# A change to a kernel

A Trainium2 kernel in raw Bass. Each change is traced through the code before it is run; then its result is given, and at the end why.

## The inputs

The reference program's inputs, by name, type and shape:

~~~text
L0_attn_a_x: float32 [16, 256, 256]
L0_attn_a_Wq: float32 [256, 256]
L0_attn_a_Wk: float32 [256, 256]
L0_attn_a_Wv: float32 [256, 256]
L0_attn_a_Wo: float32 [256, 256]
L0_attn_b_Wq: float32 [16, 256]
L0_attn_b_Wk: float32 [16, 256]
L0_attn_b_Wog: float32 [256, 256]
L0_attn_b_Wig: float32 [256, 256]
L0_attn_b_g_weight: float32 [256]
L0_ffn_gate_cp: float32 [2033]
L0_ffn_up_cp: float32 [2033]
L0_ffn_down_cp: float32 [2033]
~~~

## The kernel

This version passes the check below. Parts that the changes do not touch are left out, as marked.

~~~python
from contextlib import ExitStack
import numpy as np
import concourse.bass as bass
from concourse import mybir
ACT = mybir.ActivationFunctionType
ALU = mybir.AluOpType
AX = mybir.AxisListType
F32 = mybir.dt.float32
F32R = mybir.dt.float32r
BF16 = mybir.dt.bfloat16
P = 128
B = 16
S = 256
D = 256
NT = B * S // P
TB = S // P
CT = D // P
H = 16
DK = D // H
HH = 8
NP = H // 2
EPS = 1e-5
NEG = -3.0e38
INTER = 1024
MT = INTER // P
# ... lines 26 to 32 left out
NB = 14
FSTEP = P + 1
# ... lines 35 to 39 left out
GR = 112
AM = 3 * P
GROW = 2.0 ** 60
BIG = 3.0e38
LEAD = 2
# ... lines 45 to 50 stand in the diff
PR = HH // 2
class Signals:
    pass
def spline_rows(m):
    return 64 * (np.arange(P) // 8) + 8 * m + 1 + np.arange(P) % 8
def spline_features():
# ... lines 57 to 66 left out
    rows = np.arange(n) // D
    base = 127 * (rows // 64) + 2 * (rows % 64) - FRONT
# ... lines 69 to 84 left out
        at = 2 * NB
# ... lines 86 to 104 left out
def decay_starts():
    w = np.zeros((GR, 2, S), np.float32)
    for g, ref in ((0, 64), (1, 192), (2, 128)):
        r = slice(KG * g, KG * g + KG)
# ... lines 109 to 113 left out
def build(nc, x, a_wq, a_wk, a_wv, a_wo, b_wq, b_wk, b_wog, b_wig, g_weight, cpw_in, psi_in, feat_in, mom_in,
          starts, out):
    outer = ExitStack()
    with outer:
        def sb(name, shape, dt, where=outer):
            return where.enter_context(nc.sbuf_tensor(name, shape, dt))
# ... lines 120 to 123 left out
        bank = [outer.enter_context(nc.psum_tensor(f"bank{n}", [P, 512], F32)) for n in range(4)]
        pair_a = outer.enter_context(nc.psum_tensor("pair_a", [P, 2, 512], F32))
        pair_b = outer.enter_context(nc.psum_tensor("pair_b", [P, 2, 512], F32))
        bank_t, bank_p, bank_o, bank_y = bank
        prep_bank = [pair_a[:, 0], pair_a[:, 1], pair_b[:, 0], bank_y, bank_y, bank_o, bank_y]
        factor_bank = (bank_y, bank_t)
        max_bank = (bank_t, bank_p)
# ... lines 131 to 137 stand in the diff
        wqk_hi = sb("wqk_hi", [P, 2, CT, GR], F32R)
        wqk_lo = sb("wqk_lo", [P, 2, CT, GR], F32R)
        st = sb("st", [P, 2, TB, 6], F32)
        mv = sb("mv", [P, 2, TB, 2], F32)
# ... lines 142 to 157 left out
        frs = sb("frs", [P, 2 * TB], F32)
        fnegm = sb("fnegm", [P, 2 * TB], F32)
        fnmr = sb("fnmr", [P, 2 * TB], F32)
        spline = sb("spline", [P, 3 * MT, D], F32)
# ... lines 162 to 167 stand in the diff
        psi = flat[:, 14 * D:14 * D + MT * NF * WIN].rearrange("p (m f w) -> p m f w", m=MT, f=NF)
        wdn = flat[:, 14 * D:14 * D + 8 * WDN].rearrange("p (q h d) -> p q h d", q=4, h=CT)
        with ExitStack() as at:
            stack = sb("stack", [P, 2, 2, PR, 2, S], F32R, at)
# ... lines 172 to 178 left out
            xT_hi = sb("xT_hi", [P, 2, CT, S], F32R, at)
            xT_lo = sb("xT_lo", [P, 2, CT, S], F32R, at)
            stage = sb("stage", [P, 2, 4, S], F32R, at)
            wo = sb("wo_hi", [P, CT, D], F32R, at), sb("wo_lo", [P, CT, D], F32R, at)
            V = sb("V", [P, 2, TB, H, 32], F32, at)
            mx = sb("mx", [P, 2, 2, PR, 3], F32, at)
            mx2 = sb("mx2", [P, 2, TB, HH], F32, at)
            mrow = sb("mrow", [HH, 2, 2, S], F32R, at)
            prob = sb("prob", [P, 4, 2, 3 * P], F32, at)
            oT = sb("oT", [P, 2, 2, S], F32, at)
            rden = sb("rden", [P, 2, TB, HH], F32, at)
            att = sb("att", [P, TB, D], F32, at)
            attT_hi = sb("attT_hi", [P, CT, S], F32R, at)
            attT_lo = sb("attT_lo", [P, CT, S], F32R, at)
        with ExitStack() as ft:
            stk = sb("stk", [P, 2, MT, 2 * S], F32R, ft)
            xr = sb("xr", [P, 2 * TB, D], F32, ft)
            fs = sb("fs", [P, 2, 3, 2 * S], F32R, ft)
            gact = sb("gact", [P, 2, 2 * S], F32, ft)
# ... lines 198 to 223 left out
        fx = nc.dram_tensor("fx", [2, 3 * FROWS + P, 2 * S], F32, kind="Internal").ap()
# ... lines 225 to 232 left out
        s_ct, s_ce = sem("factors_turned"), sem("factors_stored")
# ... lines 234 to 236 left out
        s_const = sem("constants_made")
# ... lines 238 to 241 left out
        def counted(name, n):
            s = sem(name)
            per[s.name] = n
            return s
        a_bn, a_mv, a_ve = counted("a_bn", 2), counted("a_mv", 2), counted("a_ve", 1)
        a_xn = counted("a_xn", 2)
# ... lines 248 to 265 stand in the diff
        by_pe = [a_xT, a_qkp, a_vp, a_sp, a_mT, a_stp, a_pv, a_ot, a_atT, a_y]
        N_STACK = 6
        a_stk = [counted(f"a_stk{h}", 16 * N_STACK) for h in range(2)]
        a_md = [counted(f"a_md{h}", 64) for h in range(2)]
        passed_dve, passed_pool = sem("passed_dve"), sem("passed_pool")
        passed_act, passed_sp = sem("passed_act"), sem("passed_sp")
        s_out = sem("out_stored")
        def ffn_semaphores():
            f = Signals()
            def own(n, count):
                return counted(f"f_{n}", count)
# ... lines 277 to 289 left out
            f.ld = [[own(f"ld{u}{half}", 4 * MT) for half in range(2)] for u in range(2)]
# ... lines 291 to 312 left out
        def lead(eng, owned):
            for s in owned:
                eng.sem_inc(s, LEAD * per[s.name])
        def upto(s, b, k):
            return per[s.name] * (b + LEAD) + k
# ... lines 318 to 360 left out
        def stack_rows(eng, u, h, r):
            for a in range(2):
                src = slice(HALF * a, HALF * a + HALF)
                rows = slice(HALF * a + DK * r, HALF * a + DK * r + DK)
                slots = slice(2 * r, 2 * r + 2) if r < 2 else slice(0, 4, 3)
                to, of = stack[rows, u, h].bitcast(F32), stage[src, h, slots, :].bitcast(F32)
                if r < 2:
                    to, of = to.rearrange("p i k s -> p i (k s)"), of.rearrange("p k s -> p (k s)")
                eng.dma_start(to, of).then_inc(a_stk[h], 16)
        def max_row(eng, u, h, a, n):
# ... lines 371 to 376 stand in the diff
        @block.sync
        def _(sp):
            sp.dma_start(X[:, 0:TB, :], x_t[:, 0:TB, :]).then_inc(s_x[0], 16)
            load_weight(sp, 0)
            load_weight(sp, 2)
            sp.dma_start(X[:, TB:2 * TB, :], x_t[:, TB:2 * TB, :]).then_inc(s_x[1], 16)
            load_weight(sp, 3)
            sp.dma_start(X[:, 2 * TB:4 * TB, :], x_t[:, 2 * TB:4 * TB, :]).then_inc(s_x[2], 16)
            lead(sp, a_stk + a_md + f_.sp)
            def stack_half(b, u, h):
                sp.wait_ge(a_qkh, upto(a_qkh, b, h + 1))
                sp.sem_inc(passed_sp, 1)
                sp.wait_ge(a_qkl, upto(a_qkl, b, h + 1))
                sp.sem_inc(passed_sp, 1)
# ... lines 391 to 393 left out
            def max_rows(b, u, h):
                sp.wait_ge(a_ml, upto(a_ml, b, h + 1))
# ... lines 396 to 400 left out
            for b in range(2):
                if b:
                    sp.wait_ge(s_stack, 3)
                for h in range(2):
                    if b and h:
                        sp.wait_ge(a_ml, upto(a_ml, 0, 1))
                        for n in range(2):
                            max_row(sp, 0, 0, 0, n)
                    sp.wait_ge(a_qkh, upto(a_qkh, b, h + 1))
                    sp.wait_ge(a_qkl, upto(a_qkl, b, h + 1))
# ... lines 411 to 419 left out
                sp.dma_start(wdx[INTER:INTER + 1], wdn[0:1, 0, 0, 0:D]).then_inc(s_wdx, 16)
            def load_down(groups):
                sp.wait_ge(s_wdx, 32)
                for k in groups:
# ... lines 424 to 429 stand in the diff
                max_rows(b, u, 1)
                if b == 4:
                    sp.wait_ge(s_c, 24)
                    sp.dma_start(feat.rearrange("p r c -> p (r c)"), feat_in).then_inc(s_feat, 16)
# ... lines 434 to 444 left out
                if not nxt:
                    sp.wait_ge(s_zeros, 32)
                    sp.wait_ge(a_stp, upto(a_stp, B - 2, NP))
# ... lines 448 to 459 left out
            def ffn(base, store, first):
# ... lines 461 to 464 left out
                def write_x(g, u):
                    sp.wait_ge(f_.xl, upto(f_.xl, base + g, CT))
                    for half in range(2):
                        sp.sem_inc(passed_sp, 1)
                        sp.wait_ge(f_.ld[u][half], upto(f_.ld[u][half], base + g - 2 - u, 8 * MT))
# ... lines 470 to 474 left out
                def read(g, u, half):
                    sp.wait_ge(f_.xw, upto(f_.xw, base + g, 64))
                    sp.wait_ge(f_.mw, upto(f_.mw, base + g, 32))
                    sp.sem_inc(passed_sp, 1)
                    sp.wait_ge(f_.upp, upto(f_.upp, base + g - 2, MT // 2 * (half + 1)))
                    for m in range(MT // 2 * half, MT // 2 * (half + 1)):
                        at = 2 + KG * m
                        rows = fx[u, at:at + 9 * FSTEP, :].rearrange("(r q) t -> r q t", q=FSTEP)[:, 0:NB, :]
                        sp.dma_start(stk[0:NFX, u, m, :].bitcast(F32), rows).then_inc(f_.ld[u][half], 16)
# ... lines 484 to 497 left out
            def store(g):
                sp.wait_ge(f_.res, upto(f_.res, g + PAIRS, 2))
                sp.dma_start(out_t[:, bass.ds(2 * TB * g, 2 * TB), :],
                             X[:, bass.ds(2 * TB * g, 2 * TB), :]).then_inc(s_out, 16)
            def load_gla_constants():
                sp.wait_ge(a_res, upto(a_res, B - 1, 1))
# ... lines 504 to 509 left out
            sp.wait_ge(a_stp, upto(a_stp, B - 1, NP))
# ... lines 511 to 519 left out
            for half in range(2):
                f2_read(1, 1, half)
            f2_write_x(2, 0)
            run_f2(sp)
            for h in range(2):
                sp.wait_ge(f_.res, upto(f_.res, 2 * PAIRS - 1, h + 1))
                tok = slice(TB * (B - 2 + h), TB * (B - 1 + h))
                sp.dma_start(out_t[:, tok, :], X[:, tok, :]).then_inc(s_out, 16)
            sp.wait_ge(s_out, 16 * (PAIRS + 1))
        @block.gpsimd
        def _(pool):
            pool.memset(ident[:, :], 0.0).then_inc(s_ident, 1)
            pool.wait_ge(s_ident, 1)
            pool.affine_select(out=ident[:, :], in_=ident[:, :], compare_op=ALU.not_equal, fill=1.0, base=0,
                               pattern=[[-1, P]], channel_multiplier=1).then_inc(s_ident, 1)
            pool.wait_ge(s_ident, 2)
            pool.tensor_copy(ident16[:, :], ident[:, :]).then_inc(s_ident, 1)
            pool.memset(half_neg[:, :], -0.5).then_inc(s_const, 1)
            lead(pool, by_pool + f_.pool + g_.pool)
            def ones_rows(u, a):
                rows = slice(HALF * a + 2 * DK, HALF * a + HALF)
                pool.memset(stack[rows, u, :, :, 1].bitcast(F32), 1.0).then_inc(s_stack, 1)
                pool.wait_ge(s_stack, 2 * u + a)
            def rstd(b, u):
                pool.wait_ge(a_ve, upto(a_ve, b, 1))
                pool.tensor_tensor(rs[:, u, :], ve[:, u, :], half_neg[:, 0:TB], ALU.pow).then_inc(a_rs, 1)
            def mask(b, p):
                pool.wait_ge(a_e, upto(a_e, b, p + 1))
                pool.sem_inc(passed_pool, 1)
# ... lines 549 to 554 stand in the diff
                    pool.wait_ge(s_cp, 32)
                    pool.wait_ge(s_prep_ps, 7)
                else:
                    pool.wait_ge(s_c, n)
                if k < 4:
                    m = slice(2 * k, 2 * k + 2)
                    pool.tensor_tensor(prod[:, m], psi[:, m], cpw[:, w, m].rearrange("p m (o k) -> p m o k", o=1)
                                       .to_broadcast([P, 2, NF, WIN]), ALU.mult).then_inc(s_c, 1)
                elif k < 6:
                    m = slice(4 * (k - 4), 4 * (k - 4) + 4)
# ... lines 565 to 568 left out
                else:
                    dst = cx[:, w, :, 0].bitcast(F32) if w < 2 else cd[:, :, :]
                    pool.tensor_tensor(dst, prod[:, :, :, 0], prod[:, :, :, 2], ALU.add).then_inc(s_c, 1)
# ... lines 572 to 575 left out
            pool.wait_ge(s_const, 1)
            ones_rows(0, 1)
            rstd(0, 0)
            pool.memset(quarter[:, :], 0.25).then_inc(s_const, 1)
# ... lines 580 to 600 stand in the diff
                        low_factors(p - 4)
                    if p == 4 and nxt3:
                        rstd(b + 3, 1 - u)
                    if p == 4 and nxt2 and not nxt3:
# ... lines 605 to 644 left out
            def g_residual(n):
                pool.wait_ge(g_.mu, upto(g_.mu, n, 1))
                pool.sem_inc(passed_pool, 1)
# ... lines 648 to 677 left out
            pool.wait_ge(a_res, upto(a_res, B - 1, 1))
            pool.memset(causal01[:, :], 1.0).then_inc(s_gc, 1)
            pool.wait_ge(s_gc, 1)
            for at in (0, 2 * P):
                pool.affine_select(out=causal01[:, at:at + P], in_=causal01[:, at:at + P], compare_op=ALU.is_ge,
                                   fill=0.0, base=0, pattern=[[1, P]], channel_multiplier=-1).then_inc(s_gc, 1)
# ... lines 684 to 689 left out
        def _(pe):
            lead(pe, by_pe + f_.pe + g_.pe)
            def turn_weight(n):
                if n == 3:
                    pe.wait_ge(s_w, 16 * 5)
                    pe.wait_ge(a_v, upto(a_v, 0, 1))
                if n in (4, 6):
                    pe.wait_ge(s_prep_lo, n if n == 4 else 5)
                if n == 5:
                    pe.wait_ge(a_qkl, upto(a_qkl, 1, 2))
                if n < 6:
                    dst = prep_bank[n][:, :].rearrange("p (c o) -> p c o", c=CT)
# ... lines 702 to 710 left out
            def keep_clock(n, dst=bank_y):
                for _ in range(n):
                    pe.matmul(dst[:, 0:P], ident16[:, :], ident16[:, :], start=True, stop=True)
            def turn_x(b, u):
                pe.wait_ge(a_xn, upto(a_xn, b, 2))
                for c in range(CT):
                    for t in range(TB):
                        i = pe.transpose(bank_t[:, S * c + P * t:S * c + P * t + P], xn[:, t, P * c:P * c + P], ident[:, :])
                i.then_inc(a_xT, 1)
            def proj_qk(b, u, h, dst=bank_p):
                for n, w in enumerate((wq, wk)):
                    for c in range(CT):
                        cols = slice(P * h, P * h + P)
                        i = mm3(pe, dst[:, S * n:S * n + S], w[0][:, c, cols], w[1][:, c, cols],
                                xT_hi[:, u, c, :], xT_lo[:, u, c, :], c == 0, c == CT - 1)
                i.then_inc(a_qkp, 1)
            def proj_v(b, u):
                for t in range(TB):
                    for c in range(CT):
                        tok = slice(P * t, P * t + P)
                        i = mm3(pe, bank_y[:, D * t:D * t + D], xT_hi[:, u, c, tok], xT_lo[:, u, c, tok],
                                wv[0][:, c, :], wv[1][:, c, :], c == 0, c == CT - 1)
                i.then_inc(a_vp, 1)
            def scores(b, u, p, both=False):
# ... lines 735 to 757 stand in the diff
                for t in range(TB):
                    i = pe.transpose(max_bank[h][0:HH, P * t:P * t + P], mx2[:, h, t, :], ident[:, :])
                i.then_inc(a_mT, 1)
            def shifted(b, u, p):
# ... lines 762 to 764 left out
                pe.wait_ge(a_e, upto(a_e, b, p))
                for t, at_col in ((1, 0), (0, S)):
                    for n in range(2):
                        rows = slice(HALF * n, HALF * n + K_ST)
                        i = pe.matmul(pair_a[:, n, at_col:at_col + S], stack[rows, u, h, p % PR, 1, P * t:P * t + P],
                                      stack[rows, u, h, p % PR, 0, :], start=True, stop=True,
                                      tile_position=(HALF * n, 0))
                i.then_inc(a_stp, 1)
            def weigh(b, u, p):
                pe.wait_ge(a_pm, upto(a_pm, b, p + 2))
                if p == 0:
                    pe.wait_ge(a_v, upto(a_v, b, 1))
                if p % 4 == 0:
                    pe.wait_ge(a_o, upto(a_o, b, p // 4))
                g = (p % 4) // 2
                for hd in range(4):
                    pe.matmul(bank_o[32 * hd:32 * hd + 32, S * g:S * g + S], V[:, u, 0, 2 * p + hd, :],
                              prob[:, p % 4 + hd // 2, hd % 2, P:3 * P], start=True, stop=False,
                              tile_position=(0, 32 * hd))
                for hd in range(4):
                    i = pe.matmul(bank_o[32 * hd:32 * hd + 32, S * g + P:S * g + S], V[:, u, 1, 2 * p + hd, :],
                                  prob[:, p % 4 + hd // 2, hd % 2, 0:P], start=False, stop=True,
                                  tile_position=(0, 32 * hd))
                i.then_inc(a_pv, 2)
            def turn_o(b, h):
                pe.wait_ge(a_o, upto(a_o, b, h + 1))
# ... lines 791 to 795 left out
            def turn_att(b):
                pe.wait_ge(a_at, upto(a_at, b, 2))
# ... lines 798 to 801 left out
            def proj_out(b):
                pe.wait_ge(a_atl, upto(a_atl, b, 1))
# ... lines 804 to 809 left out
            def turn_factors(n):
                w, half = divmod(n, 2)
# ... lines 812 to 815 left out
                i.then_inc(s_ct, 1)
            def turn_down(half):
                for k in range(4):
                    i = pe.transpose(factor_bank[half][0:NF, P * k:P * k + P], cd[:, 4 * half + k, :], ident[:, :])
                i.then_inc(s_ct, 1)
            def down_rows(n):
                half, c = divmod(n, 2)
# ... lines 823 to 825 left out
                for k in range(4):
                    i = pe.matmul(factor_bank[n % 2][:, P * k:P * k + P], feat[:, 4 * half + k, P * c:P * c + P],
                                  cdT[:, 4 * half + k, :], start=True, stop=True)
                i.then_inc(s_ct, 1)
            pe.wait_ge(s_ident, 3)
            keep_clock(40, pair_b[:, 1])
# ... lines 832 to 837 left out
            keep_clock(8, pair_b[:, 1])
            pe.wait_ge(s_prep_lo, 2)
            pe.wait_ge(a_xl, upto(a_xl, 0, 1))
            proj_qk(0, 0, 0)
            proj_qk(0, 0, 1, bank_o)
            pe.wait_ge(s_prep_lo, 3)
            proj_v(0, 0)
            turn_x(1, 1)
            keep_clock(16, pair_b[:, 1])
            turn_weight(3)
            keep_clock(8, pair_b[:, 1])
# ... lines 849 to 859 stand in the diff
            proj_qk(1, 1, 1, bank_o)
# ... lines 861 to 878 stand in the diff
                        if p == 1:
                            turn_weight(6)
                            pe.wait_ge(s_prep_lo, 6)
                        if p == 4:
                            pe.wait_ge(s_prep_lo, 7)
                    if 4 <= b < 9 and p in (0, 6):
                        if p == 0:
                            pe.wait_ge(a_at, upto(a_at, b - 1, 1))
                        else:
                            pe.wait_ge(a_ml, upto(a_ml, b + 1, 1))
# ... lines 889 to 904 left out
                    if p == 1:
                        pe.wait_ge(a_res, upto(a_res, b - 2, 1))
                        turn_max(b, 1)
                    if p == 1 and nxt2:
                        pe.wait_ge(a_ml, upto(a_ml, b, 1))
                        turn_x(b + 2, u)
                    if p == 2 and nxt and not nxt2:
                        pe.wait_ge(a_ml, upto(a_ml, b, 2))
                        f1_turn(0, 0, bank_t)
                    if p == 2 and prev:
                        pe.wait_ge(a_at, upto(a_at, b - 1, 1))
                        turn_o(b - 1, 1)
                    if p == 3:
                        if nxt2:
                            pe.wait_ge(a_xl, upto(a_xl, b + 2, 1))
                            pe.wait_ge(a_ml, upto(a_ml, b, 2))
                            pe.wait_ge(a_qkl, upto(a_qkl, b + 1, 2))
                            proj_qk(b + 2, u, 0)
                        if nxt and not nxt2:
                            pe.wait_ge(a_res, upto(a_res, b - 2, 1))
                            pe.wait_ge(a_qkl, upto(a_qkl, b + 1, 2))
                            f1_turn(0, 1, bank_p)
                            pe.wait_ge(f_.xl, upto(f_.xl, 0, 1))
                        if prev:
                            pe.wait_ge(a_ml, upto(a_ml, b, 2))
                            turn_att(b - 1)
                    if p == 4 and nxt:
                        pe.wait_ge(a_at, upto(a_at, b - 1, 2))
                        proj_v(b + 1, 1 - u)
                    if p == 5:
                        if nxt2:
                            pe.wait_ge(a_qkl, upto(a_qkl, b + 2, 1))
# ... lines 937 to 939 left out
                        if nxt:
                            pe.wait_ge(a_ml, upto(a_ml, b, 2))
                            pe.wait_ge(a_atl, upto(a_atl, b - 1, 1))
                            turn_max(b + 1, 0)
                    if p == 6:
                        if nxt:
                            pe.wait_ge(a_v, upto(a_v, b + 1, 1))
                        else:
                            pe.wait_ge(a_at, upto(a_at, b - 1, 2))
                        turn_o(b, 0)
                    if p == 7 and prev:
                        if nxt2:
                            pe.wait_ge(a_qkl, upto(a_qkl, b + 2, 2))
                        elif nxt:
                            pe.wait_ge(f_.ml, upto(f_.ml, 0, 1))
                        pe.wait_ge(a_res, upto(a_res, b - 2, 1))
                        proj_out(b - 1)
                    if not nxt:
                        if p == 0:
                            pe.wait_ge(a_mx, upto(a_mx, B - 1, NP))
                            pe.wait_ge(a_res, upto(a_res, B - 3, 1))
                        if p == 2:
                            pe.wait_ge(a_ml, upto(a_ml, b, 2))
# ... lines 963 to 972 left out
            def ffn(base, ahead, tail, first):
# ... lines 974 to 986 left out
                def down(g, m):
                    pe.wait_ge(f_.il, upto(f_.il, base + g, m + 1))
                    for t in range(2 * TB):
# ... lines 990 to 992 left out
                        dst = (bank_o, bank_y)[t // TB][:, D * (t % TB):D * (t % TB) + D]
# ... lines 994 to 1127 left out
            def last_attention(m):
                if m == 0:
                    pe.wait_ge(a_at, upto(a_at, B - 1, 1))
                    turn_o(B - 1, 1)
                    keep_clock(8, bank_t)
                if m == 1:
                    turn_att(B - 1)
                    pe.wait_ge(a_res, upto(a_res, B - 2, 1))
                    keep_clock(8, bank_p)
                if m == 2:
                    pe.wait_ge(a_res, upto(a_res, B - 2, 1))
# ... lines 1139 to 1141 left out
                if m == MT - 1:
                    pe.wait_ge(a_res, upto(a_res, B - 1, 1))
# ... lines 1144 to 1155 left out
        def _(act):
# ... lines 1157 to 1164 left out
            def high_weights(n):
                act.wait_ge(s_prep_ps, n + 1)
                if n < 6:
                    act.activation(prep_dst(n, 0), prep_bank[n][:, :].rearrange("p (c o) -> p c o", c=CT),
                                   ACT.Copy).then_inc(s_prep_hi, 1)
                    return
                turned = prep_bank[6][:, 0:4 * KG].rearrange("p (m k) -> p m k", k=KG)
                for g in GROUPS:
                    act.activation(wqk_hi[:, :, :, g:g + KG].rearrange("p n c k -> p (n c) k"), turned,
                                   ACT.Copy).then_inc(s_prep_hi, 1)
            def copy_xT(b, u, used=True):
# ... lines 1176 to 1178 left out
                act.activation(xT_hi[:, u], bank_t[:, :].rearrange("p (c t) -> p c t", c=CT),
                               ACT.Copy).then_inc(a_xh, 1)
            def copy_qk(b, h, used=True, src=bank_p):
                act.wait_ge(a_qkp, upto(a_qkp, b, h + 1))
                if used:
                    act.wait_ge(a_stk[h], upto(a_stk[h], b - 1, 16 * N_STACK))
                act.activation(stage[:, h, 0:4:3, :], src[:, :].rearrange("p (n t) -> p n t", n=2),
                               ACT.Copy).then_inc(a_qkh, 1)
            def copy_v(b, u):
                act.wait_ge(a_vp, upto(a_vp, b, 1))
                act.wait_ge(a_pv, upto(a_pv, b - 2, NP))
                act.activation(V[:, u, :, :, 0:DK], bank_y[:, :].rearrange("p (t h w) -> p t h w", t=TB, h=H),
                               ACT.Copy).then_inc(a_v, 1)
            def exps(b, p):
                act.wait_ge(a_stp, upto(a_stp, b, p + 1))
# ... lines 1194 to 1199 stand in the diff
                act.activation(oT[:, h], bank_o[:, :].rearrange("p (g t) -> p g t", g=2),
                               ACT.Copy).then_inc(a_o, 1)
            def copy_att(b):
                act.wait_ge(a_atT, upto(a_atT, b, 1))
                act.wait_ge(a_y, upto(a_y, b - 1, 1))
                act.activation(attT_hi[:, :, :], bank_t[:, :].rearrange("p (c t) -> p c t", c=CT),
                               ACT.Copy).then_inc(a_ath, 1)
            def high_factors(w):
                act.wait_ge(s_c, 8 * w + 8)
                act.activation(cx[:, w, :, 1], cx[:, w, :, 0].bitcast(F32), ACT.Copy).then_inc(s_ch, 1)
            def store_factors(n):
                w, half = divmod(n, 2)
                act.wait_ge(s_ct, n + 1)
                act.activation(cst[:, w, 4 * half:4 * half + 4, :],
                               factor_bank[n % 2][0:NFX, :].rearrange("p (m k) -> p m k", m=4), ACT.Copy).then_inc(s_ce, 1)
            def store_down(half):
                act.wait_ge(s_ct, 5 + half)
                act.activation(cdT[:, 4 * half:4 * half + 4, :],
                               factor_bank[half][0:NF, :].rearrange("p (m k) -> p m k", m=4),
                               ACT.Copy).then_inc(s_ce, 1)
            def spread_rows(n):
                half, c = divmod(n, 2)
                blocks = slice(4 * half, 4 * half + 4)
                act.wait_ge(s_ct, 7 + n)
                src = factor_bank[n % 2][:, :].rearrange("p (m k j) -> p m k j", m=4, j=8)
                for s in range(2):
                    dst = wdn[:, 1:4, c, 0:D].rearrange("p q (k m s) -> p m k q s", m=MT, s=2)
                    act.activation(dst[:, blocks, :, :, s], src[:, :, :, 4 * s:4 * s + 3], ACT.Copy)
                dst = wdn[:, 0, c, 1:D + 1].rearrange("p (k m s) -> p m k s", m=MT, s=2)
                act.activation(dst[:, blocks], src[:, :, :, 3::4], ACT.Copy).then_inc(s_wdn, 1)
                if n == 3:
                    act.wait_ge(s_wdn, 4)
                    act.activation(wdn[:, 0, :, 0:1], wdn[:, 0, :, D:D + 1], ACT.Copy).then_inc(s_wdn, 1)
            def high_down(n):
                act.wait_ge(s_wd, 256)
                rows = slice(2 * n, 2 * n + 2)
                act.activation(wd_hi[:, rows, :], wd_lo[:, rows, :].bitcast(F32), ACT.Copy).then_inc(s_wdh, 1)
            def high_stack(b, h):
                act.wait_ge(a_qkh, upto(a_qkh, b, h + 1))
                if b == 0 and h == 0:
                    act.wait_ge(s_ones, 1)
                if h == 0:
                    act.wait_ge(s_stack, 1 + 2 * b)
                stack_rows(act, b, h, 2)
# ... lines 1244 to 1247 left out
            copy_qk(0, 0, False)
            high_stack(0, 0)
            copy_qk(0, 1, False, bank_o)
            high_stack(0, 1)
            act.wait_ge(s_const, 4)
# ... lines 1253 to 1269 stand in the diff
                        high_factors(b - 1)
                    if 4 <= b < 9 and p in (0, 6):
                        if b < 6:
                            store_factors(2 * (b - 4) + p // 6)
# ... lines 1274 to 1277 left out
                    if b == 1 and p == 4:
                        act.wait_ge(s_mom, 16)
                        act.activation(mom_hi[:, :, :], mom[:, :, :], ACT.Copy).then_inc(s_momh, 1)
                    if p == 7 and nxt2 and not nxt3:
                        f1_normalise(0)
                    if nxt and not nxt2:
                        if p in (2, 3):
                            f1_high_x(0, p - 2, (bank_t, bank_p)[p - 2])
                        if p == 5:
                            f1_high_moments(0, bank_p)
                        if p in (6, 7):
                            f1_normalise(1, range(TB * (p - 6), TB * (p - 5)))
                    if not nxt:
                        if p == 7:
                            act.activation(silu_first[:, :], quarter[:, :], ACT.Silu)
                        if p in (1, 6):
                            for c in range(CT):
                                f1_high_x(1 + p // 4, c, pair_b[:, c, :])
                        if p == 3:
                            f1_high_moments(1, pair_b[:, 0, :])
# ... lines 1298 to 1316 left out
            def ffn(base, ahead, tail, first):
                def normalise4(g, tiles=range(2 * TB)):
                    act.wait_ge(f_.mr, upto(f_.mr, base + g, 1))
                    act.wait_ge(f_.xT, upto(f_.xT, base + g - 1, CT))
                    act.sem_inc(passed_act, 1)
# ... lines 1322 to 1324 left out
                def high_x(g, c, src):
                    act.wait_ge(f_.xT, upto(f_.xT, base + g, c + 1))
                    act.wait_ge(f_.xw, upto(f_.xw, base + g - 1, 64))
                    act.activation(fs[:, 0, c, :], src[:, :], ACT.Copy).then_inc(f_.xh, 1)
                def high_moments(g, src):
                    act.wait_ge(f_.mp, upto(f_.mp, base + g, 1))
                    act.wait_ge(f_.mw, upto(f_.mw, base + g - 1, 32))
                    act.activation(fs[:, 0, CT, :], src[:, :], ACT.Copy).then_inc(f_.mh, 1)
                def silu(g, m):
                    act.wait_ge(f_.gp, upto(f_.gp, base + g, m + 1))
                    act.wait_ge(f_.up, upto(f_.up, base + g, m - 1))
                    act.activation(gact[:, m % 2, :], pair_a[:, m % 2, :], ACT.Silu).then_inc(f_.si, 1)
                def high_inner(g, m):
# ... lines 1338 to 1342 left out
                    act.activation(in_hi[:, m % LAG, :], inter[:, m % 2, :], ACT.Copy).then_inc(f_.ih, 1)
# ... lines 1344 to 1365 left out
            def g_high_turned(n, u, src=bank_t):
                act.wait_ge(g_.xT, upto(g_.xT, n, 1))
                act.wait_ge(g_.gi, upto(g_.gi, n - 2, 1))
                act.activation(gT_hi[:, u], src[:, :].rearrange("p (c t) -> p c t", c=CT),
                               ACT.Copy).then_inc(g_.xh, 1)
            def g_high_x(n, u):
                act.wait_ge(g_.xn, upto(g_.xn, n, 2))
                act.wait_ge(g_.o, upto(g_.o, n - 2, 2))
                act.activation(val[:, u, :, 0:D], gx[u], ACT.Copy).then_inc(g_.gh, 1)
            def g_norm(n, u):
# ... lines 1376 to 1378 left out
                act.sem_inc(passed_act, 1)
# ... lines 1380 to 1386 left out
            def g_project_used(n, u):
                act.wait_ge(g_.qk, upto(g_.qk, n, 1))
                act.wait_ge(g_.kd, upto(g_.kd, n - 2, 1))
                act.activation(kt, bank_p[0:GR, S:2 * S], ACT.Tanh, scale=0.5).then_inc(g_.kt, 1)
# ... lines 1391 to 1403 left out
            def g_high_values(n, u):
                act.wait_ge(g_.xw, upto(g_.xw, n, 1))
                act.wait_ge(g_.o, upto(g_.o, n - 2, 2))
                act.activation(val[:, u, :, D:2 * D], pair_a[:, 1, :].rearrange("p (t c) -> p t c", t=TB),
                               ACT.Copy).then_inc(g_.wh, 1)
# ... lines 1409 to 1482 left out
        def _(dve):
            dve.memset(stack[2 * DK:HALF, 0, :, :, 1].bitcast(F32), 1.0).then_inc(s_ones, 1)
            lead(dve, by_dve + f_.dve + g_.dve)
            def stats(b, u):
                for t in range(TB):
                    dve.bn_stats(st[:, u, t, :], X[:, bass.ds(TB * b + t, 1), :]).then_inc(a_bn, 1)
                dve.wait_ge(a_bn, upto(a_bn, b, TB))
                dve.sem_inc(passed_dve, 1)
                for t in range(TB):
                    dve.bn_aggr(mv[:, u, t, :], st[:, u, t, :]).then_inc(a_mv, 1)
                dve.wait_ge(a_mv, upto(a_mv, b, 2))
                dve.tensor_scalar(ve[:, u, :], mv[:, u, :, 1], EPS, None, ALU.add).then_inc(a_ve, 1)
            def normalise(b, u):
                dve.wait_ge(a_rs, upto(a_rs, b, 1))
                dve.wait_ge(a_xT, upto(a_xT, b - 1, 1))
                for t in range(TB):
                    dve.tensor_scalar(xn[:, t, :], X[:, bass.ds(TB * b + t, 1), :], mv[:, u, t, 0:1],
                                      rs[:, u, t:t + 1], ALU.subtract, ALU.mult).then_inc(a_xn, 1)
# ... lines 1501 to 1505 left out
            def low_gla_weights():
# ... lines 1507 to 1511 left out
                for g in GROUPS:
                    cols = slice(g, g + KG)
# ... lines 1514 to 1517 left out
            def low_xT(b, u, used=True):
                dve.wait_ge(a_xh, upto(a_xh, b, 1))
                if used:
                    dve.wait_ge(a_vp, upto(a_vp, b - 2, 1))
                dve.tensor_tensor(xT_lo[:, u], bank_t[:, :].rearrange("p (c t) -> p c t", c=CT),
                                  xT_hi[:, u].bitcast(F32), ALU.subtract).then_inc(a_xl, 1)
            def low_qk(b, h, src=bank_p):
# ... lines 1525 to 1539 stand in the diff
                dve.tensor_copy(mx2[:, h, 0, :], both[:, :, 2]).then_inc(a_m, 1)
                dve.tensor_tensor(mx2[:, h, 1, :], both[:, :, 0], both[:, :, 1], ALU.max).then_inc(a_m, 1)
            def split_max(b, h):
                dve.wait_ge(a_mT, upto(a_mT, b, h + 1))
                dve.wait_ge(a_md[h], upto(a_md[h], b - 1, 64))
                src = max_bank[h][0:HH, 0:S]
                dve.tensor_scalar(mrow[:, h, 0, :], src, -1.0, None, ALU.mult).then_inc(a_mh, 1)
                dve.wait_ge(a_mh, upto(a_mh, b, h + 1))
                dve.scalar_tensor_tensor(out=mrow[:, h, 1, :], in0=src, scalar=-1.0,
                                         in1=mrow[:, h, 0, :].bitcast(F32), op0=ALU.mult,
                                         op1=ALU.subtract).then_inc(a_ml, 1)
            def divide(b, h):
                dve.wait_ge(a_ot, upto(a_ot, b, h + 1))
                dve.wait_ge(a_at, upto(a_at, b - 1, h + 1))
                dve.reciprocal(rden[:, h], bank_y4[:, :, :, DK]).then_inc(a_rd, 1)
                dve.wait_ge(a_rd, upto(a_rd, b, h + 1))
                dve.wait_ge(a_atT, upto(a_atT, b - 1, 1))
                dst = att[:, :, P * h:P * h + P].rearrange("p t (h w) -> p t h w", w=DK)
                dve.tensor_tensor(dst, bank_y4[:, :, :, 0:DK],
                                  rden[:, h].rearrange("p t (h o) -> p t h o", o=1).to_broadcast([P, TB, HH, DK]),
                                  ALU.mult).then_inc(a_at, 1)
            def low_att(b):
                dve.wait_ge(a_ath, upto(a_ath, b, 1))
                dve.wait_ge(a_y, upto(a_y, b - 1, 1))
                dve.tensor_tensor(attT_lo[:, :, :], bank_t[:, :].rearrange("p (c t) -> p c t", c=CT),
                                  attT_hi[:, :, :].bitcast(F32), ALU.subtract).then_inc(a_atl, 1)
            def residual(b):
                dve.wait_ge(a_y, upto(a_y, b, 1))
                tok = X[:, bass.ds(TB * b, TB), :]
                dve.tensor_tensor(tok, bank_p[:, :].rearrange("p (t c) -> p t c", t=TB), tok,
                                  ALU.add).then_inc(a_res, 1)
# ... lines 1571 to 1579 left out
            normalise(1, 1)
            low_qk(0, 0)
            low_qk(0, 1, bank_o)
            low_xT(1, 1, False)
# ... lines 1584 to 1601 stand in the diff
            normalise(2, 0)
# ... lines 1603 to 1615 stand in the diff
                        low_xT(b + 2, u)
                    if p == 2 and prev:
                        divide(b - 1, 1)
                    if p == 3 and nxt2:
                        low_qk(b + 2, 0)
# ... lines 1621 to 1635 left out
                    if nxt2 and p == 5:
                        low_qk(b + 2, 1)
                    if nxt and not nxt2:
                        if p in (2, 3):
                            f1_low_x(0, p - 2, (bank_t, bank_p)[p - 2])
                        if p == 4:
                            f1_stats(1)
                        if p == 5:
                            f1_low_moments(0, bank_p)
                    if p == 4 and nxt2 and not nxt3:
                        dve.wait_ge(a_res, upto(a_res, 5, 1))
# ... lines 1647 to 1670 left out
            def low_down(n):
                dve.wait_ge(s_wdh, n + 1)
                rows = slice(2 * n, 2 * n + 2)
                dve.tensor_tensor(wd_lo[:, rows, :], wd_lo[:, rows, :].bitcast(F32), wd_hi[:, rows, :].bitcast(F32),
                                  ALU.subtract).then_inc(s_wdl, 1)
            def ffn(base, ahead, tail, first):
                def stats2(g, h):
                    for t in range(TB * h, TB * h + TB):
                        dve.bn_stats(fst[:, t, :], X[:, bass.ds(2 * TB * g + t, 1), :]).then_inc(f_.bn, 1)
                def mean_rest(g):
                    dve.wait_ge(f_.bn, upto(f_.bn, base + g, 4))
                    dve.sem_inc(passed_dve, 1)
# ... lines 1683 to 1859 left out
def kernel(**inputs):
# ... lines 1861 to 1872 left out
    rows = np.stack([spline_rows(m) % INTER for m in range(MT)], axis=1)
# ... lines 1874 to 1884 left out
~~~

## The check

Each version is built for the chip and then run in the instruction-level simulator with its race detector on. The run must end, and the outputs must be finite and agree with the reference within bounds. A version can fail by a data race, a semaphore race, a deadlock, NaN or inf, wrong values, a read of memory that it has not written, or a refusal by the build. The simulator fills memory that was never written with NaN and refuses most reads of bytes that still belong to an earlier tile.

## Change 1, to the kernel above

~~~diff
--- before.py
+++ after.py
@@ -45,6 +45,7 @@
 LAG = 4
 BEHIND = 3
 WDN = D + 4
+SPLINE_FREE = 10
 HALF = 64
 K_S = 3 * DK
 K_ST = K_S + 2
@@ -131,7 +132,6 @@
         X = sb("X", [P, NT, D], F32)
         ident = sb("ident", [P, P], F32)
         ident16 = sb("ident16", [P, P], BF16)
-        causal_neg = sb("causal_neg", [P, 2, 2, P], BF16)
         half_neg = sb("half_neg", [P, 2 * TB], F32)
         wog = sb("wog_hi", [P, CT, D], F32R), sb("wog_lo", [P, CT, D], F32R)
         wig = sb("wig_hi", [P, CT, D], F32R), sb("wig_lo", [P, CT, D], F32R)
@@ -162,6 +162,7 @@
         wnat = spline[:, 0:6 * CT, :].rearrange("p (w o) c -> p w o c", w=6)
         bnat = spline[0:KG, 6 * CT:6 * CT + 2, :]
         flat = spline[:, :, :].rearrange("p r c -> p (r c)")
+        diagonals = (X[:, NT - 4:NT, :], spline[:, 0:4, :])
         prod = flat[:, 0:MT * NF * WIN].rearrange("p (m f w) -> p m f w", m=MT, f=NF)
         feat = spline[0:NF, 0:MT, :]
         cdT = spline[0:NF, MT:MT + MT // 2, :].rearrange("p r (m k) -> p (r m) k", m=2)
@@ -248,18 +249,21 @@
         a_xl = counted("a_xl", 1)
         a_qkl = counted("a_qkl", 2)
         a_mx = counted("a_mx", NP)
+        a_mo = counted("a_mo", NP)
         a_m = counted("a_m", 4)
         a_mh, a_ml = counted("a_mh", 2), counted("a_ml", 2)
         a_rd, a_at = counted("a_rd", 2), counted("a_at", 2)
         a_atl = counted("a_atl", 1)
         a_res = counted("a_res", 1)
-        by_dve = [a_bn, a_mv, a_ve, a_xn, a_xl, a_qkl, a_mx, a_m, a_mh, a_ml, a_rd, a_at, a_atl, a_res]
+        by_dve = [a_bn, a_mv, a_ve, a_xn, a_xl, a_qkl, a_mx, a_mo, a_m, a_mh, a_ml, a_rd, a_at, a_atl, a_res]
         a_rs, a_pm = counted("a_rs", 1), counted("a_pm", NP)
-        by_pool = [a_rs, a_pm]
+        a_dm = counted("a_dm", NP)
+        by_pool = [a_rs, a_pm, a_dm]
         a_xh, a_qkh = counted("a_xh", 1), counted("a_qkh", 2)
         a_v, a_e = counted("a_v", 1), counted("a_e", NP)
         a_o, a_ath = counted("a_o", 2), counted("a_ath", 1)
-        by_act = [a_xh, a_qkh, a_v, a_e, a_o, a_ath]
+        a_dc = counted("a_dc", NP)
+        by_act = [a_xh, a_qkh, a_v, a_e, a_o, a_ath, a_dc]
         a_xT, a_qkp, a_vp = counted("a_xT", 1), counted("a_qkp", 2), counted("a_vp", 1)
         a_sp, a_mT, a_stp = counted("a_sp", NP), counted("a_mT", 2), counted("a_stp", NP)
         a_pv, a_ot, a_atT, a_y = counted("a_pv", NP), counted("a_ot", 2), counted("a_atT", 1), counted("a_y", 1)
@@ -371,6 +375,8 @@
             row = HALF * a + K_S + n
             eng.dma_start(stack[row:row + 1, u, h, :, 0, :].bitcast(F32),
                           mrow[PR * a:PR * a + PR, h, n, :].bitcast(F32)).then_inc(a_md[h], 16)
+        def diagonal(b, p):
+            return diagonals[b >= SPLINE_FREE][:, 2 * (p % 2):2 * (p % 2) + 2, :]
         def out_bank(u, q):
             return ((bank_o, bank_y)[q][:, :], pair_b[:, q, :])[1 - u]
         block = outer.enter_context(nc.Block())
@@ -424,6 +430,8 @@
                     sp.dma_start(wd_lo[8 * k:8 * k + 8, :, :].bitcast(F32),
                                  wdx[64 * k + 1:64 * k + 65].rearrange("(m j) d -> j m d", j=8)).then_inc(s_wd, 16)
             def period(b, j, u, prev=True, nxt=True, nxt2=True, nxt3=True):
+                if b + 4 == B - 2:
+                    sp.wait_ge(a_mx, upto(a_mx, SPLINE_FREE - 1, NP))
                 if b < B - 4:
                     ahead = bass.ds(TB * (b + 4), TB)
                     sp.dma_start(X[:, ahead, :], x_t[:, ahead, :]).then_inc(s_x[3], 16)
@@ -549,6 +557,12 @@
                 diag = prob[:, p % 4, :, 0:2 * P].rearrange("p h (t q) -> p h t q", t=2)
                 pool.affine_select(out=diag, in_=diag, compare_op=ALU.is_ge, fill=0.0, base=0,
                                    pattern=[[0, 2], [0, 2], [1, P]], channel_multiplier=-1).then_inc(a_pm, 1)
+            def mask_scores(b, p):
+                pool.wait_ge(a_dc, upto(a_dc, b, p + 1))
+                pool.sem_inc(passed_pool, 1)
+                blocks = diagonal(b, p).rearrange("p n (t k) -> p n t k", t=2)
+                pool.affine_select(out=blocks, in_=blocks, compare_op=ALU.is_ge, fill=NEG, base=0,
+                                   pattern=[[0, 2], [0, 2], [-1, P]], channel_multiplier=1).then_inc(a_dm, 1)
             def factor_piece(n):
                 w, k = divmod(n, 8)
                 if n == 0:
@@ -580,21 +594,19 @@
             pool.memset(V[:, :, :, :, DK:DK + 1], 1.0).then_inc(s_const, 1)
             pool.memset(V[:, :, :, :, DK + 1:32], 0.0).then_inc(s_const, 1)
             rstd(1, 1)
-            pool.memset(causal_neg[:, :, :, :], 0.0).then_inc(s_const, 1)
-            pool.wait_ge(s_const, 5)
-            for n in range(2):
-                i = pool.affine_select(out=causal_neg[:, n], in_=causal_neg[:, n], compare_op=ALU.is_ge,
-                                       fill=NEG, base=HALF * n, pattern=[[-HALF, 2], [1, P]],
-                                       channel_multiplier=-1)
-            i.then_inc(s_const, 1)
-            pool.wait_ge(s_const, 6)
+            pool.wait_ge(s_const, 4)
+            pool.wait_ge(a_rs, upto(a_rs, 1, 1))
             ones_rows(1, 0)
             ones_rows(1, 1)
             rstd(2, 0)
             pool.memset(zeros[:, :], 0.0).then_inc(s_zero, 1)
+            for p in range(NP):
+                mask_scores(0, p)
             def period(b, j, u, prev=True, nxt=True, nxt2=True, nxt3=True):
                 for p in range(NP):
                     mask(b, p)
+                    if nxt:
+                        mask_scores(b + 1, p)
                     if 4 <= NP * b + p < 28:
                         factor_piece(NP * b + p - 4)
                     if NP * b + p in (28, 29):
@@ -735,23 +747,14 @@
                 h = p // 4
                 if p % 4 == 0:
                     pe.wait_ge(a_stk[h], upto(a_stk[h], b, 16 * N_STACK))
-                pe.wait_ge(a_mx, upto(a_mx, b, p - both))
+                pe.wait_ge(a_dc, upto(a_dc, b, p - both))
                 dst = pair_a if both and p % 2 else pair_b
                 for t, at_col in ((1, 0), (0, S)):
                     for n in range(2):
                         rows = slice(HALF * n, HALF * n + K_S)
-                        pe.matmul(dst[:, n, at_col:at_col + S], stack[rows, u, h, p % PR, 0, P * t:P * t + P],
-                                  stack[rows, u, h, p % PR, 1, :], start=(t == 1), stop=False,
-                                  tile_position=(HALF * n, 0))
-                return dst
-            def hide_future(dst):
-                for half in range(2):
-                    for n in range(2):
-                        rows = slice(HALF * n, HALF * n + HALF)
-                        blocks = dst[:, n, P:3 * P].rearrange("p (b k) -> p b k", b=2)
-                        keys = ident16[rows, rows].rearrange("p (o k) -> p o k", o=1).to_broadcast([HALF, 2, HALF])
-                        i = pe.matmul(blocks[:, :, HALF * half:HALF * half + HALF], causal_neg[rows, n, half, :],
-                                      keys, start=False, stop=half == 1, tile_position=(HALF * n, 0))
+                        i = pe.matmul(dst[:, n, at_col:at_col + S], stack[rows, u, h, p % PR, 0, P * t:P * t + P],
+                                      stack[rows, u, h, p % PR, 1, :], start=True, stop=True,
+                                      tile_position=(HALF * n, 0))
                 i.then_inc(a_sp, 1)
             def turn_max(b, h):
                 pe.wait_ge(a_m, upto(a_m, b, 2 * h + 2))
@@ -849,11 +852,10 @@
             pe.wait_ge(a_xl, upto(a_xl, 1, 1))
             pe.wait_ge(a_qkl, upto(a_qkl, 0, 1))
             proj_qk(1, 1, 0)
-            pe.wait_ge(s_const, 6)
             pe.wait_ge(s_prep_lo, 4)
             keep_clock(16)
             for p in range(4):
-                hide_future(scores(0, 0, p, both=True))
+                scores(0, 0, p, both=True)
                 if p == 1:
                     keep_clock(8)
             pe.wait_ge(a_qkl, upto(a_qkl, 0, 2))
@@ -861,18 +863,18 @@
             turn_max(0, 0)
             keep_clock(6)
             for p in range(4, NP):
-                hide_future(scores(0, 0, p, both=True))
+                scores(0, 0, p, both=True)
                 if p == 5:
                     keep_clock(8)
             for n in range(4, 6):
                 turn_weight(n)
                 keep_clock(16, bank_t)
-            pe.wait_ge(a_mx, upto(a_mx, 0, NP))
+            pe.wait_ge(a_dc, upto(a_dc, 0, NP))
             def period(b, j, u, prev=True, nxt=True, nxt2=True, nxt3=True):
                 for p in range(NP):
                     shifted(b, u, p)
                     if nxt:
-                        hide_future(scores(b + 1, 1 - u, p))
+                        scores(b + 1, 1 - u, p)
                     if p % 2 == 0 and (p or prev):
                         weigh(b if p else b - 1, u if p else 1 - u, (p - 2) % NP)
                     if b == 0:
@@ -1194,6 +1196,12 @@
                 act.wait_ge(a_pv, upto(a_pv, b, p - 3))
                 act.activation(prob[:, p % 4], pair_a[:, :, P:4 * P], ACT.Exp,
                                scale=DK ** -0.5).then_inc(a_e, 1)
+            def copy_diagonal(b, p, src=pair_b):
+                act.wait_ge(a_mo, upto(a_mo, b, p + 1))
+                act.wait_ge(a_mx, upto(a_mx, b, p - 1))
+                if b == SPLINE_FREE and p == 0:
+                    act.wait_ge(s_ct, 10)
+                act.activation(diagonal(b, p), src[:, :, P:3 * P], ACT.Copy).then_inc(a_dc, 1)
             def copy_o(b, h):
                 act.wait_ge(a_pv, upto(a_pv, b, 4 * h + 4))
                 act.wait_ge(a_ot, upto(a_ot, b - 1, h + 1))
@@ -1253,17 +1261,24 @@
             copy_v(0, 0)
             copy_xT(1, 1, False)
             high_weights(3)
-            for h in range(2):
-                copy_qk(1, h, True, (bank_p, bank_o)[h])
-                high_stack(1, h)
+            copy_qk(1, 0, True, bank_p)
+            high_stack(1, 0)
+            for p in range(4):
+                copy_diagonal(0, p, (pair_b, pair_a)[p % 2])
+            copy_qk(1, 1, True, bank_o)
+            high_stack(1, 1)
             act.wait_ge(a_ml, upto(a_ml, 0, 1))
             for n in range(2):
                 max_row(act, 0, 0, 1, n)
+            for p in range(4, NP):
+                copy_diagonal(0, p, (pair_b, pair_a)[p % 2])
             high_weights(4)
             high_weights(5)
             def period(b, j, u, prev=True, nxt=True, nxt2=True, nxt3=True):
                 for p in range(NP):
                     exps(b, p)
+                    if nxt:
+                        copy_diagonal(b + 1, p)
                     if b == 0 and p == 1:
                         high_weights(6)
                     if b in (1, 2) and p == 5:
@@ -1525,15 +1540,18 @@
                 dve.wait_ge(a_qkh, upto(a_qkh, b, h + 1))
                 dve.tensor_tensor(stage[:, h, 2:0:-1, :], src[:, :].rearrange("p (n t) -> p n t", n=2),
                                   stage[:, h, 0:4:3, :].bitcast(F32), ALU.subtract).then_inc(a_qkl, 1)
-            def maxima(b, p, both=False):
+            def seen_maxima(b, p, both=False):
                 dve.wait_ge(a_sp, upto(a_sp, b, p + 1))
                 if p % 4 == 0:
                     dve.wait_ge(a_m, upto(a_m, b - 1, 2 * (p // 4) + 2))
-                h = p // 4
                 src = pair_a if both and p % 2 else pair_b
-                dve.tensor_reduce(mx[:, h, :, p % PR, :], src[:, :, 0:3 * P].rearrange("p n (t k) -> p n t k", t=3),
+                dve.tensor_reduce(mx[:, p // 4, :, p % PR, 0], src[:, :, 0:P], AX.X, ALU.max).then_inc(a_mo, 1)
+            def diagonal_maxima(b, p):
+                dve.wait_ge(a_dm, upto(a_dm, b, p + 1))
+                dve.tensor_reduce(mx[:, p // 4, :, p % PR, 1:3], diagonal(b, p).rearrange("p n (t k) -> p n t k", t=2),
                                   AX.X, ALU.max).then_inc(a_mx, 1)
             def merge_max(b, h):
+                dve.wait_ge(a_mo, upto(a_mo, b, 4 * h + 4))
                 dve.wait_ge(a_mx, upto(a_mx, b, 4 * h + 4))
                 dve.wait_ge(a_mT, upto(a_mT, b - 1, h + 1))
                 both = mx[:, h].rearrange("p a i k -> p (a i) k")
@@ -1584,18 +1602,22 @@
             low_weights(3)
             dve.wait_ge(s_x[2], 16)
             stats(2, 0)
-            maxima(0, 0, both=True)
-            maxima(0, 1, both=True)
-            low_qk(1, 0)
-            maxima(0, 2, both=True)
-            maxima(0, 3, both=True)
+            for p in range(4):
+                seen_maxima(0, p, both=True)
+                if p:
+                    diagonal_maxima(0, p - 1)
+                if p == 1:
+                    low_qk(1, 0)
+            diagonal_maxima(0, 3)
             merge_max(0, 0)
-            maxima(0, 4, both=True)
             split_max(0, 0)
-            maxima(0, 5, both=True)
-            low_qk(1, 1, bank_o)
-            maxima(0, 6, both=True)
-            maxima(0, 7, both=True)
+            for p in range(4, NP):
+                seen_maxima(0, p, both=True)
+                if p > 4:
+                    diagonal_maxima(0, p - 1)
+                if p == 5:
+                    low_qk(1, 1, bank_o)
+            diagonal_maxima(0, NP - 1)
             merge_max(0, 1)
             low_weights(4)
             low_weights(5)
@@ -1603,13 +1625,16 @@
             def period(b, j, u, prev=True, nxt=True, nxt2=True, nxt3=True):
                 for p in range(NP):
                     if nxt:
-                        maxima(b + 1, p)
+                        seen_maxima(b + 1, p)
+                        if p:
+                            diagonal_maxima(b + 1, p - 1)
                         if b == 0 and p == 1:
                             low_gla_weights()
-                        if p == 3:
+                        if p == 4:
                             merge_max(b + 1, 0)
-                        if p == 7:
-                            merge_max(b + 1, 1)
+                    if p == 0 and prev:
+                        diagonal_maxima(b, NP - 1)
+                        merge_max(b, 1)
                     if p == 1:
                         split_max(b, 1)
                     if p == 1 and nxt2:
~~~

### Trace

1. The diff, hunk by hunk.
   - `SPLINE_FREE = 10` is added and `causal_neg` (1024 B per partition) is removed.
   - `diagonals` names X tiles 28..31 and spline rows 0..3.
   - `a_mo` (DVE), `a_dm` (Pool) and `a_dc` (ACT) are added, eight per batch, each in its engine's list.
   - SP waits on `a_mx` before loading batch 14.
   - Pool gains `mask_scores` and loses the causal constant and two `s_const` counts.
   - PE loses `hide_future`; `scores` uses start=True, stop=True and waits on `a_dc`.
   - ACT gains `copy_diagonal`, and its prologue is reordered.
   - DVE splits `maxima` into `seen_maxima` and `diagonal_maxima`; the merges move.

2. Shapes. `src[:, :, P:3 * P]` is [128,2,256], and `diagonal(b,p)` is two 256-wide rows, slot p%2. Tile t=1 is written at columns 0..255 and t=0 at 256..511. Columns 128..255 are thus the diagonal of t=1, and 256..383 that of t=0. `seen_maxima` reduces 0..127 into k=0; the diagonals go to k=1 and 2. `merge_max` takes k=2 for t=0 and max(k0,k1) for t=1, which matches. Queries lie on partitions and keys in columns, so q - k >= 0 is the right test for the affine select with pattern -1 and multiplier 1.

3. Does the second start=True in a bank destroy the t=1 half? The Trainium skill's PSUM page says that first_mm clears written-bits over the bank and quadrants and leaves the data. Nothing accumulates here afterwards, so both halves survive. The two row tiles n=0 and n=1 write different banks of the pair. `then_inc` rides the last matmul, and matmuls complete in program order.

4. Engine legality: Pool touches only X or spline, both SBUF. ACT and DVE read PSUM and write fp32 SBUF. `b` is already compared in Python (`if b < B - 4`, `4 <= b < 9`), so the boolean index of `diagonals` is an ordinary one.

5. Can DVE and ACT meet on one pair_b bank? `copy_diagonal` waits `a_mo` at (b, p+1), after the DVE reduce. PE waits `a_dc` at (b, p), i.e. copy p-1 done, before overwriting pair_b. With both=True it waits for copy p-2, right for alternating pairs. For p=0, b=0 the value is 8*2-1 = 15 against a lead of 16. Entering the loop, PE waits `a_dc` at (0,8) before `shifted` uses pair_a. The last period's wait on `a_mx` at (15,8) implies every copy, so pair_b is free there too.

6. Diagonal slots. Copy p needs the reduction of p-2: `a_mx` at (b, p-1) means reductions 0..p-2. For p=0 it is seven of the previous batch, whose number 6 used slot 0; for p=1 it is all eight, including number 7 in slot 1. Pool writes after `a_dc` and DVE reads after `a_dm`. The slots close.

7. X tail against loads. Batches 0..9 use tiles 28..31. Batch 14 is loaded in period 10 and batch 15 in period 11; batches 0..3 come first, then b+4. At b=10 SP waits `a_mx` at (9,8): 8*11+8 = 96. Reduction (9,7) runs in period 9, p=0, so it can be met. It covers the ACT and Pool writes through `a_dc` and `a_dm`.

8. Spline rows 0..3 against feat and prod. Batch 10 starts copying in period 9. feat occupies rows 0..7 and is last read by `down_rows`. `s_ct` counts 4 factors, 2 downs and 4 rows, i.e. 10, and ACT waits for exactly 10. The PE window `4 <= b < 9`, p in (0,6) offers ten places, ending in period 8, so the wait is satisfiable. prod's 24 pieces precede the feat load through `s_c` 24. cdT begins at row 8 and wdn at row 14, outside the scratch. Later users in left-out lines cannot be seen; the printed GLA load waits for `a_res` of the last batch.

9. Constants. `s_const` now gets half_neg, quarter and two V memsets: 4. ACT waits 4, Pool waits 4, and PE's wait for 6 is removed with its only printed need. The old wait for 5 after the fifth memset confirms the count.

10. Prologue deadlock? Pool reaches `mask_scores(0,0)` after `rstd(2,0)`, which needs `stats(2,0)`, issued by DVE before the maxima. ACT does copy_qk(1,0), whose `high_stack` needs `s_stack` 3, supplied by Pool earlier. Then DVE runs seen0, seen1, diag0, low_qk(1,0), seen2, diag1, seen3, diag2, diag3. Copy 2 needs diag0 and copy 3 needs diag1, both earlier. PE's scores 3 needs copy 1. `turn_max(0,0)` follows merge; `split_max` gives `a_ml`, which ACT awaits before copies 4..7. Scores 4 and 5 need only copies 2 and 3. DVE's low_qk(1,1) needs copy_qk(1,1), ahead of that `a_ml` wait. No cycle.

11. Middle period, b=5. DVE p=0: seen(6,0), diag(5,7), merge(5,1); at p=1 seen(6,1), diag(6,0), split(5,1). PE p=1 does scores(6,1), needing copy(6,0), then `turn_max(5,1)` on `a_m`. Copy(6,1) needs diag(5,7), issued at DVE p=0. At p=4 diag(6,3) precedes merge(6,0), and PE turns it at p=5. seen(6,4) waits for merge(5,1), already at p=0. Thus mx halves are not overwritten early, and `merge_max` waits both `a_mo` and `a_mx`.

12. New dependency of DVE on Pool: Pool at p=4 waits in `rstd(b + 3)` for statistics. If DVE produced them only after diag of p=5, a cycle would form. The placement of `stats` in the period is left out; the printed neighbour `if p == 4 and nxt2 and not nxt3` puts the matching FFN work at p=4, and diag(b+1,3) needs only Pool p=3. No printed line shows a cycle.

13. Last period, b=15: nxt is false, so no copies or mask_scores are issued. DVE still performs diag(15,7) and merge(15,1) at p=0 under prev, matching PE's waits. In period 0 prev is false and both were already done in the prologue, so the counts remain eight per batch.

14. Forecast: the riskiest access is the ACT copy into spline rows at batch 10, closed by `act.wait_ge(s_ct, 10)`; next is the X load closed by SP's wait on `a_mx`. The residual risk lies in left-out lines, chiefly the stats placement and the total of semaphores. The change is expected to pass.

Verdict before the run: it passes the check (chance of passing: 82 in 100).

### Result

The version passed the check. It also gave the right result on a Trainium2 chip.

## Why change 1 passed

A near version failed with a data race:

~~~text
RaceCondition: Serialization hazard (Pool instruction with Q7 core 2 writing SBUF partitions 32-47 then Pool instruction with Q7 core 0 writing SBUF partitions 32-47): the earlier instruction is Pool instruction #15 and engine Pool is only synchronized with Pool instructions through #11 when the current instruction issues; two Q7 cores both reading, or both writing, the same 16 SBUF partitions at the same time can corrupt data and hang the Pool engine (seen on trn2 hardware). Make the Pool engine wait for the earlier instruction's completion before it issues the current one.
Earlier instruction:
[cut]
~~~

From that version to this one:

~~~diff
--- before.py
+++ after.py
@@ -595,4 +595,6 @@
             pool.memset(V[:, :, :, :, DK + 1:32], 0.0).then_inc(s_const, 1)
             rstd(1, 1)
+            pool.wait_ge(s_const, 4)
+            pool.wait_ge(a_rs, upto(a_rs, 1, 1))
             ones_rows(1, 0)
             ones_rows(1, 1)
~~~

The easiest place to break was the Pool queue just before `ones_rows(1, 0)`. The instructions ahead of it, the `quarter` memset, the two `V` memsets and the power in `rstd(1, 1)`, start at partition 0, so core 2 writes partitions 32-47. `ones_rows(1, 0)` starts at 0 + 2*16 = 32, so there core 0 writes partitions 32-47. The Trainium skill's GPSIMD page says consecutive Pool instructions are no barrier between cores. The message states the rule that decides: Pool must wait for the earlier instruction's completion.

Removing the causal constant also removed `pool.wait_ge(s_const, 5)` and `pool.wait_ge(s_const, 6)`, which had covered the memsets. This version has `pool.wait_ge(s_const, 4)`, reached by `half_neg`, `quarter` and both `V` memsets, and `pool.wait_ge(a_rs, upto(a_rs, 1, 1))`, value 1*(1+2)+1 = 4, a lead of 2 plus two `rstd` calls.

The near version lacks exactly these two waits, and its message names core 2 then core 0 on partitions 32-47. The later instruction is `ones_rows(1, 0)`: it is the only printed Pool write that starts at partition 32, and the two waits that repair the race stand directly before it. The earlier, #15, is likely a `V` memset or the `rstd(1, 1)` power; the cut message does not name it.

The trace in hindsight. The forecast was right. Steps 5 to 8 decided it with recounted values: `a_mx` 8*11+8 = 96, `s_ct` 4+2+4 = 10, slots freed by `a_mx` at (b, p-1). Step 9 counts `s_const` to 4 correctly but treats "Pool waits 4" as bookkeeping only. It does not say what that wait orders, and no step mentions the `a_rs` wait. The change of start partition on Pool, which the near version shows to be the sharp risk, was therefore not closed, and step 14 names other accesses as riskiest. Steps 8 and 12 rest partly on left-out lines (later spline users, placement of `stats`); the pass settles both doubts in the simulator, and the chip result was also right.

To carry over. When a change removes a block on the Pool queue together with its waits, check whether neighbouring Pool instructions start at different partitions. If they do, find the wait or the explicit drain that still stands between them and shows each earlier one complete.
